# A change to a kernel

A Trainium2 kernel in Tile for eight cores. Each change is traced through the code before it is run; then its result is given, and at the end why.

## The reference

~~~python
import numpy as np
import jax
import jax.numpy as jnp
def _softmax(x, axis=-1):
    return jax.nn.softmax(x, axis=axis)
def _gelu(x):
    return jax.nn.gelu(x, approximate=True)
def _silu(x):
    return jax.nn.silu(x)
def _sigmoid(x):
    return jax.nn.sigmoid(x)
def _layernorm(x, axis=-1, eps=1e-05):
    m = jnp.mean(x, axis=axis, keepdims=True)
    v = jnp.var(x, axis=axis, keepdims=True)
    return (x - m) / jnp.sqrt(v + eps)
def _scatter_add(tgt, idx, src, axis=0):
    return tgt.at[idx].add(src)
def _segment_sum(src, seg, n):
    return jax.ops.segment_sum(src, seg, n)
kernel_name = 'mk_seq_preln_d1_jaxref_r8_77fbf1'
def setup_float32(seed: int=0):
    np.random.seed(seed)
    _w = jnp.asarray
    def _L0_attn_setup():
        import jax, jax.numpy as jnp
        import numpy as np
        N_HEADS = 16
        key = jax.random.key(0)
        ks = jax.random.split(key, 9)
        B, S, D = (2, 256, 256)
        s = 0.02
        return {'X': jax.random.normal(ks[0], (B, S, D), jnp.float32), 'Wq': jax.random.normal(ks[1], (D, D), jnp.float32) * s, 'bq': jax.random.normal(ks[2], (D,), jnp.float32) * s, 'Wk': jax.random.normal(ks[3], (D, D), jnp.float32) * s, 'bk': jax.random.normal(ks[4], (D,), jnp.float32) * s, 'Wv': jax.random.normal(ks[5], (D, D), jnp.float32) * s, 'bv': jax.random.normal(ks[6], (D,), jnp.float32) * s, 'Wo': jax.random.normal(ks[7], (D, D), jnp.float32) * s, 'bo': jax.random.normal(ks[8], (D,), jnp.float32) * s}
    _L0_attn_in = _L0_attn_setup()
    def _L0_ffn_setup():
        import jax, jax.numpy as jnp
        import numpy as np
        K_TOP = 2
        key = jax.random.key(0)
        k0, k1, k2 = jax.random.split(key, 3)
        B, S, D, E, F = (4, 256, 256, 8, 256)
        x = jax.random.normal(k0, (B, S, D), dtype=jnp.float32)
        Wr = jax.random.normal(k1, (D, E), dtype=jnp.float32) * 0.02
        We = jax.random.normal(k2, (E, D, F), dtype=jnp.float32) * 0.02
        be = jnp.zeros((E, F), dtype=jnp.float32)
        return {'x': x, 'Wr': Wr, 'We': We, 'be': be}
    _L0_ffn_in = _L0_ffn_setup()
    _d = {'L0_attn_X': _L0_attn_in['X'], 'L0_attn_Wq': _L0_attn_in['Wq'], 'L0_attn_bq': _L0_attn_in['bq'], 'L0_attn_Wk': _L0_attn_in['Wk'], 'L0_attn_bk': _L0_attn_in['bk'], 'L0_attn_Wv': _L0_attn_in['Wv'], 'L0_attn_bv': _L0_attn_in['bv'], 'L0_attn_Wo': _L0_attn_in['Wo'], 'L0_attn_bo': _L0_attn_in['bo'], 'L0_ffn_Wr': _L0_ffn_in['Wr'], 'L0_ffn_We': _L0_ffn_in['We'], 'L0_ffn_be': _L0_ffn_in['be']}
    _x0 = _d['L0_attn_X']
    _d['L0_attn_X'] = jax.random.normal(jax.random.fold_in(jax.random.key(0), 1), (1, 2048, 256), dtype=_x0.dtype)
    del _x0
    return _d
def reference_float32(L0_attn_X, L0_attn_Wq, L0_attn_bq, L0_attn_Wk, L0_attn_bk, L0_attn_Wv, L0_attn_bv, L0_attn_Wo, L0_attn_bo, L0_ffn_Wr, L0_ffn_We, L0_ffn_be):
    def _L0_attn_ref(X, Wq, bq, Wk, bk, Wv, bv, Wo, bo):
        import jax, jax.numpy as jnp
        import numpy as np
        N_HEADS = 16
        B, S, D = X.shape
        H = N_HEADS
        d_head = D // H
        scale = jnp.asarray(1.0 / np.sqrt(np.sqrt(d_head)), X.dtype)
        Q = (X @ Wq.T + bq).reshape(B, S, H, d_head) * scale
        K = (X @ Wk.T + bk).reshape(B, S, H, d_head) * scale
        V = (X @ Wv.T + bv).reshape(B, S, H, d_head)
        scores = jnp.einsum('bqhd,bkhd->bhqk', Q, K)
        causal = jnp.tril(jnp.ones((S, S), bool))
        scores = jnp.where(causal[None, None], scores, -jnp.inf)
        attn = jax.nn.softmax(scores.astype(jnp.float32), axis=-1).astype(X.dtype)
        out = jnp.einsum('bhqk,bkhd->bqhd', attn, V).reshape(B, S, D)
        return out @ Wo.T + bo
    def _L0_ffn_ref(x, Wr, We, be):
        import jax, jax.numpy as jnp
        import numpy as np
        K_TOP = 2
        logits = jnp.einsum('bsd,de->bse', x, Wr)
        w, sel = jax.lax.top_k(logits, K_TOP)
        w = jax.nn.softmax(w, axis=-1)
        E = We.shape[0]
        gate = jnp.einsum('bsk,bske->bse', w, jax.nn.one_hot(sel, E, dtype=w.dtype))
        out = jnp.zeros(x.shape[:2] + (We.shape[2],), dtype=x.dtype)
        for e in range(E):
            out = out + gate[..., e:e + 1] * (jnp.einsum('bsd,df->bsf', x, We[e]) + be[e])
        return out
    x = L0_attn_X
    x = x + _L0_attn_ref(_layernorm(x, axis=-1), L0_attn_Wq, L0_attn_bq, L0_attn_Wk, L0_attn_bk, L0_attn_Wv, L0_attn_bv, L0_attn_Wo, L0_attn_bo)
    x = x + _L0_ffn_ref(_layernorm(x, axis=-1), L0_ffn_Wr, L0_ffn_We, L0_ffn_be)
    return x
_drawn_inputs = setup_float32
def setup_float32(seed=0):
    import zlib
    import numpy as np
    out = dict(_drawn_inputs(seed))
    spreads = {'L0_ffn_be': (0.0, 0.1)}
    factors = {'L0_attn_Wq': 8.0,
     'L0_attn_bq': 8.0,
     'L0_attn_Wk': 8.0,
     'L0_attn_bk': 8.0,
     'L0_attn_Wv': 4.347,
     'L0_attn_bv': 2.722}
    for name, (base, spread) in spreads.items():
        noise = np.random.default_rng([zlib.crc32(name.encode()), seed]).standard_normal(out[name].shape)
        drawn = base * np.exp(spread * noise) if base else spread * noise
        out[name] = jnp.asarray(drawn.astype(out[name].dtype))
    for name, factor in factors.items():
        out[name] = (out[name] * factor).astype(out[name].dtype)
    return out
def setup_inputs():
    return {k: jnp.asarray(v).astype(jnp.bfloat16) for k, v in setup_float32(0).items()}
def reference(**inputs):
    out = reference_float32(**{k: v.astype(jnp.float32) for k, v in inputs.items()})
    return jax.tree.map(lambda v: v.astype(jnp.bfloat16), out)
~~~

## The kernel

This version passes the check below.

~~~python
import math
from concourse import bass, mybir
from concourse.libnrt import CoreAddress, get_dma_mask_from_physical, logical_to_physical_core_id
F32 = mybir.dt.float32
BF16 = mybir.dt.bfloat16
F16 = mybir.dt.float16
I32 = mybir.dt.int32
ACT = mybir.ActivationFunctionType
ALU = mybir.AluOpType
S, D, H, DH, E = 2048, 256, 16, 16, 8
P = 128
EPS = 1e-5
NEG = -1.0e9
SHIFT = 45.0
DEN_LO, DEN_HI = 1.2e-32, 1.0e33
SAFE = P
def input_shard_spec():
    return {}
def kernel(tc, ins, outs):
    nc = tc.nc
    X = ins["L0_attn_X"][0]
    out = outs[0]
    Wq, Wk, Wv, Wo = (ins["L0_attn_W" + n][:] for n in "qkvo")
    bq, bv, bo = (ins["L0_attn_b" + n][:] for n in "qvo")
    Wr, We, be = (ins["L0_ffn_" + n][:] for n in ("Wr", "We", "be"))
    with (
        tc.sbuf_pool(name="const", bufs=1) as cp,
        tc.sbuf_pool(name="work", bufs=2) as wp,
        tc.psum_pool(name="sc", bufs=2) as scp,
        tc.psum_pool(name="oa", bufs=1) as oap,
        tc.psum_pool(name="wk", bufs=2) as wkp,
    ):
        with tc.manual_schedule():
            body(tc, nc, X, out, (Wq, Wk, Wv, Wo), (bq, bv, bo), (Wr, We, be), cp, wp, scp, oap, wkp)
def body(tc, nc, X, out, attn_w, attn_b, ffn, cp, wp, scp, oap, wkp):
    Wq, Wk, Wv, Wo = attn_w
    bq, bv, bo = attn_b
    Wr, We, be = ffn
    V, A, G, T, SP = nc.vector, nc.scalar, nc.gpsimd, nc.tensor, nc.sync
    A.preload_act_table_set("natural_log_exp_and_others")
    xq = [cp.tile([P, D], BF16, name=f"xq{t}") for t in range(2)]
    xk = [cp.tile([P, 4, D], BF16, name=f"xk{q}") for q in range(4)]
    w_sb = {n: cp.tile([P, 2, D], BF16, name=f"w{n}") for n in "qkvo"}
    bqc = cp.tile([P, 2], BF16, name="bqc")
    bvb = cp.tile([P, D], BF16, name="bvb")
    bo_z = cp.tile([P, D], BF16, name="bo_z")
    wr_sb = cp.tile([P, 2, E], BF16, name="wr_sb")
    we_sb = cp.tile([P, 2, E, D], BF16, name="we_sb")
    be_sb = cp.tile([E, D], BF16, name="be_sb")
    Xk = X.rearrange("(q j p) d -> q p j d", q=4, p=P)
    Xq = X.rearrange("(t p c) d -> c t p d", t=2, c=8)
    def wsrc(w):
        return w.rearrange("(a p) d -> p a d", p=P)
    A.dma_start(out=w_sb["q"][:], in_=wsrc(Wq))
    A.dma_start(out=xk[0][:, 0, :], in_=Xk[0][:, 0, :])
    A.dma_start(out=w_sb["k"][:], in_=wsrc(Wk))
    pid = SP.partition_id()
    SP.dma_start(out=xq[0][:], in_=Xq[bass.ds(pid, 1)][0, 0])
    SP.dma_start(out=bqc[:], in_=bq.rearrange("(a p) -> p a", p=P))
    SP.dma_start(out=xk[0][:, 1:4, :], in_=Xk[0][:, 1:4, :])
    SP.dma_start(out=w_sb["v"][:], in_=wsrc(Wv))
    SP.dma_start(out=xq[1][:], in_=Xq[bass.ds(pid, 1)][0, 1])
    SP.dma_start(out=bvb[:], in_=bv.partition_broadcast(P))
    SP.dma_start(out=xk[1][:], in_=Xk[1])
    SP.dma_start(out=w_sb["o"][:], in_=wsrc(Wo))
    SP.dma_start(out=xk[2][:], in_=Xk[2])
    SP.dma_start(out=xk[3][:], in_=Xk[3])
    SP.dma_start(out=wr_sb[:], in_=Wr.rearrange("(a p) e -> p a e", p=P))
    SP.dma_start(out=be_sb[:], in_=be)
    for a in range(2):
        SP.dma_start(out=we_sb[:, a], in_=We.rearrange("e (a p) f -> a p e f", p=P)[a])
    warm = cp.tile([P, 512], BF16, name="warm")
    G.memset(warm[:], 0.0)
    identf = cp.tile([P, P], F16, name="identf")
    identb = cp.tile([P, P], BF16, name="identb")
    for t in (identb, identf):
        G.memset(t[:], 0.0)
        G.affine_select(out=t[:], in_=t[:], compare_op=ALU.not_equal, fill=1.0, base=0,
                        pattern=[[-1, P]], channel_multiplier=1)
    epst = cp.tile([P, 1], F32, name="epst")
    mhalf = cp.tile([P, 1], F32, name="mhalf")
    half = cp.tile([P, 1], F32, name="half")
    for tile, value in ((epst, EPS), (mhalf, -0.5), (half, 0.5)):
        G.memset(tile[:], value)
    hsel = cp.tile([P, 4, 1], F32, name="hsel")
    G.memset(hsel[:], 1.0)
    for h in range(2):
        sl = slice(64 * h, 64 * h + 64)
        G.affine_select(out=hsel[sl], in_=hsel[sl], compare_op=ALU.is_ge, fill=0.0, base=0,
                        pattern=[[-16, 4], [0, 1]], channel_multiplier=1)
        G.affine_select(out=hsel[sl], in_=hsel[sl], compare_op=ALU.is_ge, fill=0.0, base=15,
                        pattern=[[16, 4], [0, 1]], channel_multiplier=-1)
    bqf = cp.tile([P, 2], F32, name="bqf")
    W0 = P + 8
    mt = cp.tile([P, W0], F32, name="mt")
    kind = cp.tile([P, P], BF16, name="kind")
    qind = cp.tile([P, 4, 16], BF16, name="qind")
    G.memset(mt[:], 0.0)
    G.memset(qind[:], 0.0)
    for h in range(2):
        sl = slice(64 * h, 64 * h + 64)
        G.affine_select(out=mt[sl], in_=mt[sl], compare_op=ALU.is_ge, fill=NEG, base=7,
                        pattern=[[-1, W0]], channel_multiplier=8)
        G.affine_select(out=qind[sl], in_=qind[sl], compare_op=ALU.not_equal, fill=1.0, base=0,
                        pattern=[[0, 4], [-1, 16]], channel_multiplier=1)
    gpid = G.partition_id()
    G.tensor_copy(out=kind[:], in_=mt[:, bass.ds(7 - gpid, P)])
    G.tensor_copy(out=bqf[:], in_=bqc[:])
    vp = [cp.tile([P, 4, H, 32], BF16, name=f"vp{q}") for q in range(4)]
    mine = [cp.tile([P, D], BF16, name=f"mine{t}") for t in range(2)]
    every = [cp.tile([P, 7, D], BF16, name=f"every{t}") for t in range(2)]
    for q in range(2):
        V.memset(vp[q][:, :, :, 16:32], 1.0)
    row0 = cp.tile([P, P], BF16, name="row0")
    ones = cp.tile([P, 1], F16, name="ones")
    G.memset(ones[:], 1.0)
    ok = [cp.tile([P, 4, 4, 1], F16, name=f"ok{t}") for t in range(2)]
    flag = [cp.tile([1, 1], I32, name=f"flag{t}") for t in range(2)]
    wT = {n: cp.tile([P, 2, D], BF16, name=f"wT{n}") for n in "qkvo"}
    def transpose_w(n, eng, early=False):
        if early:
            ps = scp.tile([P, 2, 2, D], BF16, name="sc")[:, 0]
        else:
            ps = wkp.tile([P, 2, D], BF16, name="wk")[:]
        for a in range(2):
            for b in range(2):
                T.transpose(ps[:, b, a * P:(a + 1) * P], w_sb[n][:, a, b * P:(b + 1) * P], identb[:])
        evac(eng, wT[n][:], ps)
    def evac(eng, dst, src):
        if eng is A:
            A.copy(out=dst, in_=src)
        else:
            V.tensor_copy(out=dst, in_=src)
    def stats(*pairs):
        sts = [wp.tile([P, 6], F32, name="st1", bufs=8) for _ in pairs]
        for st, (_, src) in zip(sts, pairs):
            V.bn_stats(out=st[:], in_=src)
        for st, (dst, _) in zip(sts, pairs):
            V.bn_aggr(out=dst, in_=st[:])
    class Norm:
        def __init__(self, n, name):
            self.mv = cp.tile([P, n, 2], F32, name="mv" + name)
            self.r = cp.tile([P, n], F32, name="r" + name)
            self.nm = cp.tile([P, n], F32, name="n" + name)
        def rstd_part(self, lo, hi):
            r = self.r[:, lo:hi]
            G.tensor_scalar(out=r, in0=self.mv[:, lo:hi, 1], scalar1=EPS, scalar2=None, op0=ALU.add)
            G.tensor_tensor(out=r, in0=r, in1=mhalf[:].to_broadcast([P, hi - lo]), op=ALU.pow)
        def nmr(self):
            G.tensor_tensor(out=self.nm[:], in0=self.mv[:, :, 0], in1=self.r[:], op=ALU.mult)
            G.tensor_scalar(out=self.nm[:], in0=self.nm[:], scalar1=-1.0, scalar2=None, op0=ALU.mult)
        def rstd(self, eng=G):
            if eng is G:
                self.rstd_part(0, self.mv.shape[1])
            else:
                A.activation(self.r[:], self.mv[:, :, 1], ACT.Ln, bias=epst[:, 0:1])
                A.activation(self.r[:], self.r[:], ACT.Exp, scale=-0.5)
        def apply(self, eng, i, dst, src):
            if eng is G:
                G.tensor_scalar(out=dst, in0=src, scalar1=self.r[:, i:i + 1], scalar2=self.nm[:, i:i + 1],
                                op0=ALU.mult, op1=ALU.add)
            else:
                eng.tensor_scalar(out=dst, in0=src, scalar1=self.mv[:, i, 0:1], scalar2=self.r[:, i:i + 1],
                                  op0=ALU.subtract, op1=ALU.mult)
    n_first = Norm(2, "f")
    n_k1 = Norm(1, "k01")
    n_k0 = Norm(2, "k0")
    n_q1 = Norm(1, "q1")
    n_k = {q: Norm(4, f"k{q}") for q in (1, 2, 3)}
    xqh = [cp.tile([P, D], F16, name=f"xqh{t}") for t in range(2)]
    xqT = [cp.tile([P, 2, P], F16, name=f"xqT{t}") for t in range(2)]
    qz = [[cp.tile([P, 4, P], F16, name=f"qz{t}{ch}") for ch in range(2)] for t in range(2)]
    def q_T(t):
        ps = wkp.tile([P, 2, P], F16, name="wk")
        for b in range(2):
            T.transpose(ps[:, b, :], xqh[t][:, b * P:(b + 1) * P], identf[:])
        V.tensor_copy(out=xqT[t][:], in_=ps[:])
    def q_proj(t):
        ps = wkp.tile([P, 2, 1, P], F32, name="wk")
        for ch in range(2):
            for b in range(2):
                T.matmul(ps[:, ch, 0, :], lhsT=wT["q"][:, b, ch * P:(ch + 1) * P], rhs=xqT[t][:, b, :],
                         start=(b == 0), stop=(b == 1))
        return ps
    def q_pad(t, ch, ps):
        V.scalar_tensor_tensor(
            out=qz[t][ch][:], in0=ps[:, ch].to_broadcast([P, 4, P]), scalar=bqf[:, ch:ch + 1],
            in1=hsel[:].to_broadcast([P, 4, P]), op0=ALU.add, op1=ALU.mult)
    xh = [[cp.tile([P, D], F16, name=f"xh{j}") for j in range(4 * q, 4 * q + 4)] for q in range(4)]
    xT = [cp.tile([P, 2, 4 * P], F16, name=f"xT{q}") for q in range(4)]
    kT = [cp.tile([P, 2, 4 * P], F16, name=f"kT{q}") for q in range(4)]
    def key_T(q, lo, hi, eng=V):
        n = hi - lo
        ps = wkp.tile([P, 2, n * P], F16, name="wk")
        for i in range(n):
            for b in range(2):
                T.transpose(ps[:, b, i * P:(i + 1) * P], xh[q][lo + i][:, b * P:(b + 1) * P], identf[:])
        evac(eng, xT[q][:, :, lo * P:hi * P], ps[:])
    def key_k(q, ch, lo=0, hi=4, eng=V):
        chs = [ch] if ch is not None else [0, 1]
        n = hi - lo
        ps = wkp.tile([P, len(chs), n * P], F32, name="wk")
        for i, c in enumerate(chs):
            for b in range(2):
                T.matmul(ps[:, i], lhsT=wT["k"][:, b, c * P:(c + 1) * P], rhs=xT[q][:, b, lo * P:hi * P],
                         start=(b == 0), stop=(b == 1))
        evac(eng, kT[q][:, chs[0]:chs[-1] + 1, lo * P:hi * P], ps[:])
    def key_v(q, lo, hi):
        n = hi - lo
        ps = wkp.tile([P, n, H, DH], F32, name="wk")
        for i in range(n):
            for b in range(2):
                T.matmul(ps[:, i], lhsT=xT[q][:, b, (lo + i) * P:(lo + i + 1) * P], rhs=wT["v"][:, b, :],
                         start=(b == 0), stop=(b == 1))
        V.tensor_tensor(
            out=vp[q][:, lo:hi, :, 0:16], in0=ps[:],
            in1=bvb[:].rearrange("p (o h d) -> p o h d", o=1, d=DH).to_broadcast([P, n, H, DH]), op=ALU.add)
    def key_stats(q, lo=0, hi=4):
        stats(*[(n_k[q].mv[:, i, :], xk[q][:, i, :]) for i in range(lo, hi)])
    def key_norm(q):
        n_k[q].rstd(G)
        n_k[q].nmr()
        for i in range(4):
            n_k[q].apply(G, i, xh[q][i][:], xk[q][:, i, :])
    spin_ps = []
    def spin(n, width=512):
        ps = spin_ps[-1]
        for _ in range(n):
            T.matmul(ps[:, 0:width], lhsT=warm[:, 0:P], rhs=warm[:, 0:width], start=True, stop=True,
                     skip_group_check=True)
    spin_ps.append(oap.tile([P, 4, P], F32, name="oacc1")[:].rearrange("p a b -> p (a b)"))
    spin(5)
    stats((n_first.mv[:, 1, :], xk[0][:, 0, :]))
    transpose_w("q", A, True)
    stats((n_first.mv[:, 0, :], xq[0][:]))
    n_first.rstd(A)
    transpose_w("k", A, True)
    spin(2)
    n_first.apply(V, 0, xqh[0][:], xq[0][:])
    n_first.apply(V, 1, xh[0][0][:], xk[0][:, 0, :])
    stats((n_k1.mv[:, 0, :], xk[0][:, 1, :]))
    n_k1.rstd()
    n_k1.nmr()
    n_k1.apply(G, 0, xh[0][1][:], xk[0][:, 1, :])
    q_T(0)
    key_T(0, 0, 1, A)
    stats((n_k0.mv[:, 0, :], xk[0][:, 2, :]))
    spin(2)
    ps_q = q_proj(0)
    q_pad(0, 0, ps_q)
    key_k(0, None, 0, 1, A)
    stats((n_k0.mv[:, 1, :], xk[0][:, 3, :]))
    n_k0.rstd()
    G.memset(bo_z[:], 0.0)
    G.memset(row0[:], 0.0)
    G.memset(row0[0:1, :], 1.0)
    SP.dma_start(out=bo_z[0:1, :], in_=bo.unsqueeze(0))
    spin(2)
    key_T(0, 1, 2, A)
    spin(1)
    ov = out[0].rearrange("(t p c) d -> t p c d", t=2, c=8)
    coll = tc.collective(replica_groups=[list(range(8))], shared_outs=[e[:] for e in every], sems=2)
    opened = []
    def open_gather():
        for t in range(2):
            G.memset(every[t][:], 0.0)
        opened.append(coll.__enter__())
    def send(t):
        (cc,) = opened
        for arm in tc.SwitchCoreId([mybir.EngineType.Pool], n=128):
            rank = arm.logical % 8
            base = arm.logical - rank
            dst = logical_to_physical_core_id(base, arm.node_id_4)
            if rank:
                peer = CoreAddress.from_physical(dst)
                cc.remote_dma(
                    every[t][:, rank - 1, :], mine[t][:], remote_sem=cc.sems[t], pid=peer.pnc,
                    routing_id=peer.rid, dma_engine_mask=get_dma_mask_from_physical(arm.pa.phys, dst))
            else:
                cc.wait_entry_barrier(synchronizes=[every[t][:]])
                inc = 0
                for r in range(1, 8):
                    src = logical_to_physical_core_id(base + r, arm.node_id_4)
                    inc += get_dma_mask_from_physical(src, dst).bit_count()
                cc.wait_inc(cc.sems[t], inc, acquire=[every[t][:]])
    oacc = [oap.tile([P, 4, P], F32, name=f"oacc{t}") for t in range(2)]
    def head_of(g, m):
        return (g // 2) * 8 + 2 * m + (g % 2)
    def one(t, j):
        w = P - max(16 * j - P * t, 0)
        return [(t, j, w, (0, 1))] if w <= 64 else [(t, j, w, (0,)), (t, j, w, (1,))]
    def mix(*blocks):
        return [u for b in blocks for u in b]
    units = mix(*[one(0, j) for j in range(4)], *[one(1, j) for j in range(3)])
    units += mix(one(1, 3), *[one(0, j) for j in range(4, 8)], *[one(1, j) for j in (4, 5, 6, 7, 8, 9, 10, 11, 14, 15, 12, 13)])
    n_u = len(units)
    ptiles = {}
    def scores(u):
        t, j, w, chs = units[u]
        q, jj = divmod(j, 4)
        diag = j >= 8 * t
        ps = scp.tile([P, 2, 512], F32, name="sc")
        for ci, ch in enumerate(chs):
            for rt in range(2):
                rows = slice(64 * rt, 64 * rt + 64)
                o = ps[:, rt, ci * 4 * w:(ci + 1) * 4 * w].rearrange("p (a w) -> p a w", w=w)
                T.matmul(o, lhsT=kT[q][rows, ch, jj * P:(jj + 1) * P], rhs=qz[t][ch][rows, :, P - w:P],
                         start=(ci == 0), stop=not diag, skip_group_check=True)
                if diag:
                    T.matmul(o[:, :, 0:16], lhsT=kind[rows, :], rhs=qind[rows, :, :],
                             start=False, stop=True, skip_group_check=True)
        units_ps[u] = ps
        if u >= 2:
            exps(u)
    units_ps = {}
    def exps(u):
        t, j, w, chs = units[u]
        ps = units_ps.pop(u)
        n = len(chs)
        pt = wp.tile([P, 2, 4 * n * w], BF16, name="pt", bufs=8)
        A.activation(pt[:], ps[:, :, 0:4 * n * w], ACT.Exp, scale=0.25, bias=-SHIFT)
        ptiles[u] = pt
    started = set()
    def pv(u):
        t, j, w, chs = units[u]
        q, jj = divmod(j, 4)
        pt = ptiles.pop(u)
        for ci, ch in enumerate(chs):
            for gi in range(2):
                for m in range(4):
                    rt, a = m // 2, 2 * (m % 2) + gi
                    key = (t, m)
                    lo = ci * 4 * w + a * w
                    T.matmul(oacc[t][32 * m:32 * m + 32, 2 * ch + gi, P - w:P],
                             lhsT=vp[q][:, jj, head_of(2 * ch + gi, m), :], rhs=pt[:, rt, lo:lo + w],
                             start=key not in started, stop=True, skip_group_check=True)
                    started.add(key)
    class Tail:
        def __init__(self, t, tag=""):
            self.t = t
            self.tag = tag
            mk = lambda shape, dt, name: cp.tile(shape, dt, name=f"{name}_{t}{tag}")
            self.tr = {}
            self.oT = mk([P, 2, P], BF16, "oT")
            self.x2 = mk([P, D], F32, "x2")
            self.mv = mk([P, 2], F32, "mv")
            self.rs = mk([P, 1], F32, "rs")
            self.sd = mk([P, 1], F32, "sd")
            self.ve = mk([P, 1], F32, "ve")
            self.x2T = mk([P, 2, P], F16, "x2T")
            self.mx = mk([P, 8], F32, "mx")
            self.sub = mk([P, E + 6], F32, "sub")
            self.top = mk([P, 8], F32, "top")
            self.rep = mk([P, E + 6], F32, "rep")
            G.memset(self.sub[:, E:E + 6], 1.0)
            G.memset(self.top[:, 2:8], 1.0)
            self.el = mk([P, E], F32, "el")
            self.num = mk([P, E], F32, "num")
            self.numS = mk([P, E], F16, "numS")
            self.den = mk([P, 1], F32, "den")
            self.rd = mk([P, 1], F32, "rd")
            self.gT = mk([E, P], F16, "gT")
        def norm(self, b0, b1, tr=None):
            t, n = self.t, b1 - b0
            given = tr is not None
            if not given:
                tr = cp.tile([P, 4, n, 32], F32, name=f"tr{t}{b0}")
            rec = cp.tile([P, 4, n, 1], F32, name=f"rec{t}{b0}{self.tag}")
            on = cp.tile([P, 2, n, 2, 16], BF16, name=f"on{t}{b0}{self.tag}")
            if given:
                pass
            elif n == 4:
                V.transpose(out=tr[:].rearrange("p g b r -> p (g b r)"),
                            in_=oacc[t][:].rearrange("p g q -> p (g q)"))
            else:
                V.transpose(out=tr[:].rearrange("p g b r -> p g (b r)"), in_=oacc[t][:, :, 32 * b0:32 * b1])
            V.reciprocal(out=rec[:], in_=tr[:, :, :, 16:17])
            self.tr[b0] = tr
            for gp in range(2):
                V.tensor_tensor(
                    out=on[:, gp].rearrange("p b g d -> p g b d"), in0=tr[:, 2 * gp:2 * gp + 2, :, 0:16],
                    in1=rec[:, 2 * gp:2 * gp + 2].to_broadcast([P, 2, n, 16]), op=ALU.mult)
            if n == 4:
                V.transpose(out=self.oT[:].rearrange("p g q -> p (g q)"),
                            in_=on[:].rearrange("p h b g d -> p (h b g d)"))
            else:
                V.transpose(out=self.oT[:, :, 32 * b0:32 * b1], in_=on[:].rearrange("p h b g d -> p h (b g d)"))
        def check(self, b0, b1):
            den = self.tr[b0][:, :, :, 16:17]
            dst = ok[self.t][:, :, b0:b1]
            V.scalar_tensor_tensor(out=dst, in0=den, scalar=DEN_HI, in1=den, op0=ALU.min, op1=ALU.is_equal)
            V.scalar_tensor_tensor(out=dst, in0=den, scalar=DEN_LO, in1=dst, op0=ALU.is_ge, op1=ALU.mult)
        def pre_outT(self, pool, name):
            self.psT_t = pool.tile([P, 4, P], F32, name=name)
            self.psT = self.psT_t[:, 0:2]
            for b in range(2):
                sl = slice(b * P, (b + 1) * P)
                T.matmul(self.psT[:, b], lhsT=xqc[self.t][:, sl], rhs=identf[:], start=(b == 0), stop=False,
                         skip_group_check=True)
                T.matmul(self.psT[:, b], lhsT=boc[:, sl], rhs=row0[:], start=False, stop=False,
                         skip_group_check=True)
        def projT(self):
            for b in range(2):
                for gp in range(2):
                    T.matmul(self.psT[:, b], lhsT=woc[:, gp, b * P:(b + 1) * P], rhs=self.oT[:, gp, :],
                             start=False, stop=(gp == 1), skip_group_check=True)
        def evacT(self, eng=V):
            evac(eng, self.x2T[:], self.psT)
        def pre_out(self, ps):
            self.psa = ps
            T.matmul(self.psa, lhsT=identb[:], rhs=xq[self.t][:], start=True, stop=False)
            T.matmul(self.psa, lhsT=row0[:], rhs=bo_z[:], start=False, stop=False)
        def proj(self):
            for gp in range(2):
                T.matmul(self.psa, lhsT=self.oT[:, gp, :], rhs=wT["o"][:, gp, :], start=False, stop=(gp == 1))
        def stat(self):
            stats((self.mv[:], self.psa))
        def keep(self, eng=V):
            evac(eng, self.x2[:], self.psa)
        def rstd(self, eng=G):
            if eng is A:
                A.activation(self.ve[:], self.mv[:, 1:2], ACT.Ln, bias=epst[:, 0:1])
                A.activation(self.rs[:], self.ve[:], ACT.Exp, scale=-0.5)
                A.activation(self.sd[:], self.ve[:], ACT.Exp, scale=0.5)
                return
            G.tensor_scalar(out=self.ve[:], in0=self.mv[:, 1:2], scalar1=EPS, scalar2=None, op0=ALU.add)
            for out, power in ((self.rs, mhalf), (self.sd, half)):
                G.tensor_tensor(out=out[:], in0=self.ve[:], in1=power[:], op=ALU.pow)
        def logits(self):
            ps = wkp.tile([P, 64], F32, name="wk")
            self.psl = ps[:, 0:E]
            self.psg = ps[0:1, 16:32]
            for b in range(2):
                T.matmul(self.psl, lhsT=self.x2T[:, b, :], rhs=wr_sb[:, b, :],
                         start=(b == 0), stop=(b == 1))
            if not self.tag:
                T.matmul(self.psg, lhsT=ones[:], rhs=ok[self.t][:].rearrange("p g b o -> p (g b o)"),
                         start=True, stop=True)
        def guard(self):
            V.tensor_reduce(out=flag[self.t][:], in_=self.psg, op=ALU.min, axis=mybir.AxisListType.X)
        def route_a(self):
            V.max(out=self.mx[:], in_=self.psl)
            V.tensor_scalar(out=self.sub[:, 0:E], in0=self.psl, scalar1=self.mx[:, 0:1], scalar2=None,
                            op0=ALU.subtract)
            V.tensor_scalar(out=self.top[:, 0:2], in0=self.mx[:, 0:2], scalar1=self.mx[:, 0:1], scalar2=None,
                            op0=ALU.subtract)
            V.match_replace(out=self.rep[:], in_to_replace=self.top[:], in_values=self.sub[:], imm_value=2.0)
        def route_b(self):
            A.activation(self.el[:], self.sub[:, 0:E], ACT.Exp, scale=self.rs[:, 0:1])
        def route_c(self):
            V.scalar_tensor_tensor(out=self.num[:], in0=self.rep[:, 0:E], scalar=2.0, in1=self.el[:],
                                   op0=ALU.is_equal, op1=ALU.mult)
            G.tensor_tensor(out=self.numS[:], in0=self.num[:], in1=self.sd[:].to_broadcast([P, E]), op=ALU.mult)
        def route_d(self):
            V.tensor_reduce(out=self.den[:], in_=self.num[:], op=ALU.add, axis=mybir.AxisListType.X)
            V.reciprocal(out=self.rd[:], in_=self.den[:])
            V.tensor_tensor(out=self.rd[:], in0=self.rd[:], in1=self.rs[:], op=ALU.mult)
        def gate_T(self, eng=V, ps=None):
            if ps is None:
                ps = wkp.tile([E, P], F16, name="wk")[:]
            T.transpose(ps, self.numS[:], identf[:])
            evac(eng, self.gT[:], ps)
        def expert_mm(self, ep, ps):
            for b in range(2):
                T.matmul(ps, lhsT=self.x2T[:, b, :],
                         rhs=we_sb[:, b, 2 * ep:2 * ep + 2, :].rearrange("p e f -> p (e f)"),
                         start=(b == 0), stop=(b == 1))
        def bias_mm(self, ps, start=True):
            T.matmul(ps, lhsT=self.gT[:], rhs=be_sb[:], start=start, stop=True)
    woc = cp.tile([P, 2, D], F16, name="woc")
    xqc = [cp.tile([P, D], F16, name=f"xqc{t}") for t in range(2)]
    boc = cp.tile([P, D], F16, name="boc")
    wmv = cp.tile([P, 3, 2], F32, name="wmv")
    nmean = [cp.tile([P, 1], F32, name=f"nmean{t}") for t in range(2)]
    def center_x(t):
        mean = (n_first if t == 0 else n_q1).mv[:, 0, 0:1]
        G.tensor_scalar(out=nmean[t][:], in0=mean, scalar1=-1.0, scalar2=None, op0=ALU.mult)
        G.tensor_scalar(out=xqc[t][:], in0=xq[t][:], scalar1=nmean[t][:, 0:1], scalar2=None, op0=ALU.add)
    def center_w():
        srcs = [wT["o"][:, 0, :], wT["o"][:, 1, :], bo_z[:]]
        stats(*[(wmv[:, i, :], src) for i, src in enumerate(srcs)])
        for i, (dst, src) in enumerate(zip((woc[:, 0, :], woc[:, 1, :], boc[:]), srcs)):
            V.tensor_scalar(out=dst, in0=src, scalar1=wmv[:, i, 0:1], scalar2=None, op0=ALU.subtract)
    tails = [Tail(0), Tail(1)]
    t0, t1 = tails
    def projT_of(tl):
        tl.pre_outT(oap, "oacc0")
        tl.projT()
        tl.evacT()
    def proj_of(tl):
        tl.pre_out(wkp.tile([P, D], F32, name="wk")[:])
        tl.proj()
        tl.stat()
        tl.keep()
    def logits_of(tl):
        tl.logits()
        tl.route_a()
        if not tl.tag:
            tl.guard()
    def gates_of(tl):
        tl.route_b()
        tl.route_c()
        tl.route_d()
    def bias_of(tl):
        ps = wkp.tile([P, D], F32, name="wk")
        tl.bias_mm(ps[:])
        if tl.t and tl.tag:
            V.tensor_tensor(out=gsum[0], in0=ps[:], in1=tl.acc[:], op=ALU.add)
            V.tensor_copy(out=t1.rd[:], in_=tl.rd[:])
            V.tensor_copy(out=t1.x2[:], in_=tl.x2[:])
            return
        nxt = wp.tile([P, D], F32, name="acc")
        V.tensor_tensor(out=nxt[:], in0=ps[:], in1=tl.acc[:], op=ALU.add)
        V.scalar_tensor_tensor(out=mine[tl.t][:], in0=nxt[:], scalar=tl.rd[:, 0:1], in1=tl.x2[:],
                               op0=ALU.mult, op1=ALU.add)
    def expert_of(tl, ep):
        ps_t = oap.tile([P, 4, P], F32, name=f"oacc{1 - tl.t if tl.tag else 0}")
        ps = ps_t[:].rearrange("p a b -> p (a b)").rearrange("p (e f) -> p e f", f=D)
        tl.expert_mm(ep, ps.rearrange("p e f -> p (e f)"))
        for k in range(2):
            e = 2 * ep + k
            nxt = wp.tile([P, D], F32, name="acc")
            if e == 0:
                V.tensor_scalar(out=nxt[:], in0=ps[:, k, :], scalar1=tl.num[:, 0:1], scalar2=None, op0=ALU.mult)
            else:
                V.scalar_tensor_tensor(out=nxt[:], in0=ps[:, k, :], scalar=tl.num[:, e:e + 1], in1=tl.acc[:],
                                       op0=ALU.mult, op1=ALU.add)
            tl.acc = nxt
    def exact(t):
        with tc.sbuf_pool(name=f"exact{t}", bufs=1) as xp:
            exact_body(t, xp)
    def exact_body(t, xp):
        wide = (t + 1) * 1024
        mtx = xp.tile([P, wide + 8], F32, name=f"mtx{t}")
        mask = xp.tile([P, wide], F32, name=f"mask{t}")
        G.memset(mtx[:], 0.0)
        G.affine_select(out=mtx[:], in_=mtx[:], compare_op=ALU.is_ge, fill=NEG, base=7 + 1024 * t,
                        pattern=[[-1, wide + 8]], channel_multiplier=8)
        G.tensor_copy(out=mask[:], in_=mtx[:, bass.ds(7 - gpid, wide)])
        qa = xp.tile([P, 2, 4, P], F16, name=f"qa{t}")
        for ch in range(2):
            G.tensor_copy(out=qa[:, ch], in_=qz[t][ch][:])
        tr = cp.tile([P, 4, 4, 32], F32, name=f"trx{t}")
        scx = scp.tile([P, 2, 512], F32, name="sc")
        with tc.For_i(0, 2) as ch:
            with tc.For_i(0, 2) as gi:
                qs = xp.tile([P, 2, 1, P], F16, name=f"qs{t}")
                ks = xp.tile([P, 1, wide], F16, name=f"ks{t}")
                vs = xp.tile([P, wide // P, 1, 4, 1, 32], BF16, name=f"vs{t}")
                for i in range(2):
                    G.tensor_copy(out=qs[:, i], in_=qa[:, bass.ds(ch, 1), bass.ds(2 * i + gi, 1), :])
                for i in range(wide // 512):
                    G.tensor_copy(out=ks[:, :, 512 * i:512 * i + 512], in_=kT[i][:, bass.ds(ch, 1), :])
                    G.tensor_copy(
                        out=vs[:, 4 * i:4 * i + 4],
                        in_=vp[i][:].rearrange("p j (h m l) d -> p j h m l d", h=2, m=4)[
                            :, :, bass.ds(ch, 1), :, bass.ds(gi, 1), :])
                acc = oap.tile([P, 4, P], F32, name=f"oacc{1 - t}")
                for m in range(4):
                    rt = m // 2
                    rows = slice(64 * rt, 64 * rt + 64)
                    sx = xp.tile([P, wide], F32, name=f"sx{t}")
                    for i in range(t + 1):
                        ps = scx
                        for k in range(2):
                            T.matmul(ps[:, k], lhsT=qs[rows, m % 2, 0, :],
                                     rhs=ks[rows, 0, 512 * (2 * i + k):512 * (2 * i + k + 1)], start=True, stop=True)
                        V.tensor_tensor(
                            out=sx[:, 1024 * i:1024 * i + 1024], in0=ps[:].rearrange("p a b -> p (a b)"),
                            in1=mask[:, 1024 * i:1024 * i + 1024], op=ALU.add)
                    top = xp.tile([P, 1], F32, name="topx")
                    V.tensor_reduce(out=top[:], in_=sx[:], op=ALU.max, axis=mybir.AxisListType.X)
                    V.tensor_scalar(out=top[:], in0=top[:], scalar1=-0.25, scalar2=None, op0=ALU.mult)
                    px = xp.tile([P, wide], BF16, name=f"px{t}")
                    A.activation(px[:], sx[:], ACT.Exp, scale=0.25, bias=top[:, 0:1])
                    for i in range(wide // 512):
                        ps = wkp.tile([P, 4, P], BF16, name="wk")
                        for k in range(4):
                            T.transpose(ps[:, k], px[:, 512 * i + P * k:512 * i + P * k + P], identb[:])
                        pT = xp.tile([P, 4, P], BF16, name="pTx")
                        V.tensor_copy(out=pT[:], in_=ps[:])
                        for k in range(4):
                            T.matmul(acc[32 * m:32 * m + 32, 0, :],
                                     lhsT=vs[:, 4 * i + k, 0, m, 0, :], rhs=pT[:, k],
                                     start=(i == 0 and k == 0), stop=True, skip_group_check=True)
                V.transpose(out=tr[:, bass.ds(2 * ch + gi, 1)].rearrange("p g b r -> p (g b r)"), in_=acc[:, 0, :])
        tl = Tail(t, "x")
        tl.norm(0, 4, tr)
        tl.pre_outT(oap, f"oacc{1 - t}")
        tl.projT()
        tl.evacT()
        proj_of(tl)
        tl.rstd()
        logits_of(tl)
        gates_of(tl)
        for ep in range(4):
            expert_of(tl, ep)
        tl.gate_T()
        bias_of(tl)
    five = (mybir.EngineType.SP, mybir.EngineType.PE, mybir.EngineType.DVE, mybir.EngineType.Activation, mybir.EngineType.Pool)
    safe_of = {}
    gsum = []
    def load_flag(t):
        safe_of[t] = nc.values_load(flag[t][:], engines=five, min_val=0, max_val=P)
    def fallback(t):
        safe = safe_of[t]
        with tc.If(safe >= SAFE, preferred_fallthrough_block=False) as is_safe:
            pass
        with is_safe.Else():
            exact(t)
    bg = {}
    def at(p, f, *a):
        bg.setdefault(p, []).append((f, a))
    def q1_proj():
        ps = q_proj(1)
        q_pad(1, 0, ps)
        q_pad(1, 1, ps)
    def key_norm1(lo, hi):
        for i in range(lo, hi):
            n_k[1].apply(V, i, xh[1][i][:], xk[1][:, i, :])
    for p, steps in {
        0: [(key_stats, 1, 0, 2), (n_k[1].rstd_part, 0, 2)],
        1: [(q1_proj,), (key_stats, 1, 2, 4), (n_k[1].rstd_part, 2, 4)],
        2: [(key_norm1, 0, 2)],
        3: [(key_v, 0, 2, 4), (key_norm1, 2, 4), (key_stats, 2), (key_norm, 2)],
        4: [(key_T, 1, 0, 2), (key_T, 1, 2, 4)],
        5: [(key_k, 1, None, 0, 2), (key_stats, 3), (key_norm, 3), (center_x, 0), (center_x, 1)],
        6: [(key_v, 1, 0, 2), (key_k, 1, None, 2, 4)],
        7: [(key_v, 1, 2, 4), (key_T, 2, 0, 2)],
        8: [(key_T, 2, 2, 4), (transpose_w, "o", V)],
        9: [(key_k, 2, None, 0, 2), (t0.norm, 0, 4), (center_w,), (t0.check, 0, 4)],
        10: [(projT_of, t0), (proj_of, t0)],
        11: [(t0.rstd,), (key_k, 2, None, 2, 4), (logits_of, t0)],
        12: [(key_v, 2, 0, 2), (key_T, 3, 2, 4), (t0.route_b,)],
        13: [(key_k, 3, None, 2, 4), (t0.route_c,), (t0.route_d,), (key_T, 3, 0, 2)],
        14: [(t0.gate_T,), (expert_of, t0, 0), (key_k, 3, None, 0, 2)],
        15: [(expert_of, t0, 1), (key_v, 2, 2, 4)],
        16: [(expert_of, t0, 2), (key_v, 3, 2, 4)],
        17: [(expert_of, t0, 3), (key_v, 3, 0, 2), (bias_of, t0), (load_flag, 0)],
        18: [(t1.norm, 0, 2)],
    }.items():
        for f, *a in steps:
            at(p, f, *a)
    scores(0)
    exps(0)
    q_pad(0, 1, ps_q)
    key_k(0, None, 1, 2)
    spin(1)
    scores(1)
    exps(1)
    for i in (2, 3):
        n_k0.apply(V, i - 2, xh[0][i][:], xk[0][:, i, :])
    stats((n_q1.mv[:, 0, :], xq[1][:]))
    n_q1.rstd()
    for q in (2, 3):
        G.memset(vp[q][:, :, :, 16:32], 1.0)
    open_gather()
    scores(2)
    key_T(0, 2, 4)
    transpose_w("v", V)
    spin(1)
    scores(3)
    key_k(0, 0, 2, 4)
    key_k(0, 1, 2, 4)
    n_q1.apply(V, 0, xqh[1][:], xq[1][:])
    key_v(0, 0, 2)
    q_T(1)
    for p in range(n_u // 2):
        for u in (2 * p + 2, 2 * p + 3):
            if 4 <= u < n_u:
                scores(u)
        for u in ((), (0, 1), (2, 3), (), (4, 5, 6, 7), (8, 9, 10, 11))[p] if p < 6 else (2 * p, 2 * p + 1):
            pv(u)
        for f, a in bg.pop(p, []):
            f(*a)
    t1.pre_outT(oap, "oacc0")
    t1.pre_out(scp.tile([P, 2, 512], F32, name="sc")[:, 0, 0:D])
    t1.norm(2, 4)
    fallback(0)
    send(0)
    SP.dma_start(out=ov[0][:, 0:1], in_=mine[0][:].rearrange("p (o d) -> p o d", o=1))
    SP.dma_start(out=ov[0][:, 1:8], in_=every[0][:])
    t1.projT()
    t1.proj()
    t1.check(0, 2)
    t1.check(2, 4)
    t1.evacT(A)
    t1.stat()
    t1.rstd(A)
    t1.keep(A)
    spin_ps.append(wkp.tile([P, 512], F32, name="wk")[:])
    spin(2)
    t1.logits()
    def bank(ps):
        return ps.rearrange("p (e f) -> p e f", f=D)
    pse = []
    for ep in range(4):
        if ep == 2:
            ps = oap.tile([P, 4, P], F32, name="oacc0")[:].rearrange("p a b -> p (a b)")
        elif ep == 1:
            ps = scp.tile([P, 2, 512], F32, name="sc")[:, 0]
        else:
            ps = wkp.tile([P, 512], F32, name="wk")[:]
        pse.append(bank(ps))
        if ep == 3:
            t1.route_a()
            t1.guard()
            t1.route_b()
            t1.route_c()
        t1.expert_mm(ep, ps)
    gsum.append(oap.tile([P, 4, P], F32, name="oacc1")[:].rearrange("p a b -> p (a b)")[:, 0:D])
    tmp = [cp.tile([P, D], BF16, name=f"tmp{e}") for e in range(E)]
    t1.gate_T(A, scp.tile([P, 2, 1024], F16, name="sc")[0:E, 0, 0:P])
    t1.bias_mm(gsum[0])
    for k in range(4):
        ea, ev = (0, 1, 4, 5)[k], (2, 3, 6, 7)[k]
        A.activation(tmp[ea][:], pse[ea // 2][:, ea % 2, :], ACT.Copy, scale=t1.num[:, ea:ea + 1])
        V.tensor_scalar(out=tmp[ev][:], in0=pse[ev // 2][:, ev % 2, :], scalar1=t1.num[:, ev:ev + 1], scalar2=None,
                        op0=ALU.mult)
        for e in (ea, ev):
            T.matmul(gsum[0], lhsT=identb[:], rhs=tmp[e][:], start=False, stop=(e == 7), skip_group_check=True)
    load_flag(1)
    t1.route_d()
    fallback(1)
    V.scalar_tensor_tensor(out=mine[1][:], in0=gsum[0], scalar=t1.rd[:, 0:1], in1=t1.x2[:],
                           op0=ALU.mult, op1=ALU.add)
    send(1)
    coll.__exit__(None, None, None)
    SP.dma_start(out=ov[1][:, 0:1], in_=mine[1][:].rearrange("p (o d) -> p o d", o=1))
    SP.dma_start(out=ov[1][:, 1:8], in_=every[1][:])
~~~

## The check

Each version is built for the chip and then run in the instruction-level simulator with its race detector on. The run must end, and the outputs must be finite and agree with the reference within bounds. A version can fail by a data race, a semaphore race, a deadlock, NaN or inf, wrong values, a read of memory that it has not written, or a refusal by the build. The simulator fills memory that was never written with NaN and refuses most reads of bytes that still belong to an earlier tile. Tile gives a tile its slot at its first write; tiles of one tag take their slots in the order in which the code first writes them, while other ready work may be reordered; a deadlock over slots is found when the kernel is built.

## Change 1, to the kernel above

~~~diff
--- before.py
+++ after.py
@@ -46,7 +46,8 @@
     bo_z = cp.tile([P, D], BF16, name="bo_z")
     wr_sb = cp.tile([P, 2, E], BF16, name="wr_sb")
     we_sb = cp.tile([P, 2, E, D], BF16, name="we_sb")
-    be_sb = cp.tile([E, D], BF16, name="be_sb")
+    be_sb = cp.tile([2 * E, D], BF16, name="be_sb")
+    sel = cp.tile([2 * E, E, P], F16, name="sel")
     Xk = X.rearrange("(q j p) d -> q p j d", q=4, p=P)
     Xq = X.rearrange("(t p c) d -> c t p d", t=2, c=8)
     def wsrc(w):
@@ -66,7 +67,7 @@
     SP.dma_start(out=xk[2][:], in_=Xk[2])
     SP.dma_start(out=xk[3][:], in_=Xk[3])
     SP.dma_start(out=wr_sb[:], in_=Wr.rearrange("(a p) e -> p a e", p=P))
-    SP.dma_start(out=be_sb[:], in_=be)
+    SP.dma_start(out=be_sb[0:E], in_=be)
     for a in range(2):
         SP.dma_start(out=we_sb[:, a], in_=We.rearrange("e (a p) f -> a p e f", p=P)[a])
     warm = cp.tile([P, 512], BF16, name="warm")
@@ -82,6 +83,7 @@
     half = cp.tile([P, 1], F32, name="half")
     for tile, value in ((epst, EPS), (mhalf, -0.5), (half, 0.5)):
         G.memset(tile[:], value)
+    G.memset(be_sb[:], 0.0)
     hsel = cp.tile([P, 4, 1], F32, name="hsel")
     G.memset(hsel[:], 1.0)
     for h in range(2):
@@ -261,10 +263,14 @@
     ov = out[0].rearrange("(t p c) d -> t p c d", t=2, c=8)
     coll = tc.collective(replica_groups=[list(range(8))], shared_outs=[e[:] for e in every], sems=2)
     opened = []
+    def zero_slots(t):
+        G.memset(every[t][:], 0.0)
     def open_gather():
-        for t in range(2):
-            G.memset(every[t][:], 0.0)
         opened.append(coll.__enter__())
+    def selectors():
+        G.memset(sel[:], 0.0)
+        G.affine_select(out=sel[:], in_=sel[:], compare_op=ALU.not_equal, fill=1.0, base=-E,
+                        pattern=[[-1, E], [0, P]], channel_multiplier=1)
     def send(t):
         (cc,) = opened
         for arm in tc.SwitchCoreId([mybir.EngineType.Pool], n=128):
@@ -356,10 +362,11 @@
             G.memset(self.top[:, 2:8], 1.0)
             self.el = mk([P, E], F32, "el")
             self.num = mk([P, E], F32, "num")
-            self.numS = mk([P, E], F16, "numS")
+            self.ng = 2 * E if not t and not tag else E
+            self.numS = mk([P, self.ng], F16, "numS")
             self.den = mk([P, 1], F32, "den")
             self.rd = mk([P, 1], F32, "rd")
-            self.gT = mk([E, P], F16, "gT")
+            self.gT = mk([self.ng, P], F16, "gT")
         def norm(self, b0, b1, tr=None):
             t, n = self.t, b1 - b0
             given = tr is not None
@@ -433,10 +440,9 @@
             for b in range(2):
                 T.matmul(self.psl, lhsT=self.x2T[:, b, :], rhs=wr_sb[:, b, :],
                          start=(b == 0), stop=(b == 1))
-            if not self.tag:
-                T.matmul(self.psg, lhsT=ones[:], rhs=ok[self.t][:].rearrange("p g b o -> p (g b o)"),
-                         start=True, stop=True)
         def guard(self):
+            T.matmul(self.psg, lhsT=ones[:], rhs=ok[self.t][:].rearrange("p g b o -> p (g b o)"),
+                     start=True, stop=True)
             V.tensor_reduce(out=flag[self.t][:], in_=self.psg, op=ALU.min, axis=mybir.AxisListType.X)
         def route_a(self):
             V.max(out=self.mx[:], in_=self.psl)
@@ -450,14 +456,16 @@
         def route_c(self):
             V.scalar_tensor_tensor(out=self.num[:], in0=self.rep[:, 0:E], scalar=2.0, in1=self.el[:],
                                    op0=ALU.is_equal, op1=ALU.mult)
-            G.tensor_tensor(out=self.numS[:], in0=self.num[:], in1=self.sd[:].to_broadcast([P, E]), op=ALU.mult)
+            G.tensor_tensor(out=self.numS[:, 0:E], in0=self.num[:], in1=self.sd[:].to_broadcast([P, E]), op=ALU.mult)
+            if self.ng > E:
+                G.tensor_copy(out=self.numS[:, E:self.ng], in_=self.num[:])
         def route_d(self):
             V.tensor_reduce(out=self.den[:], in_=self.num[:], op=ALU.add, axis=mybir.AxisListType.X)
             V.reciprocal(out=self.rd[:], in_=self.den[:])
             V.tensor_tensor(out=self.rd[:], in0=self.rd[:], in1=self.rs[:], op=ALU.mult)
         def gate_T(self, eng=V, ps=None):
             if ps is None:
-                ps = wkp.tile([E, P], F16, name="wk")[:]
+                ps = wkp.tile([self.ng, P], F16, name="wk")[:]
             T.transpose(ps, self.numS[:], identf[:])
             evac(eng, self.gT[:], ps)
         def expert_mm(self, ep, ps):
@@ -466,7 +474,7 @@
                          rhs=we_sb[:, b, 2 * ep:2 * ep + 2, :].rearrange("p e f -> p (e f)"),
                          start=(b == 0), stop=(b == 1))
         def bias_mm(self, ps, start=True):
-            T.matmul(ps, lhsT=self.gT[:], rhs=be_sb[:], start=start, stop=True)
+            T.matmul(ps, lhsT=self.gT[:], rhs=be_sb[0:self.ng], start=start, stop=True, skip_group_check=True)
     woc = cp.tile([P, 2, D], F16, name="woc")
     xqc = [cp.tile([P, D], F16, name=f"xqc{t}") for t in range(2)]
     boc = cp.tile([P, D], F16, name="boc")
@@ -526,6 +534,28 @@
                 V.scalar_tensor_tensor(out=nxt[:], in0=ps[:, k, :], scalar=tl.num[:, e:e + 1], in1=tl.acc[:],
                                        op0=ALU.mult, op1=ALU.add)
             tl.acc = nxt
+    gb = cp.tile([P, E, 1, P], F16, name="gb")
+    xg = cp.tile([P, E, 2, P], F16, name="xg")
+    t0_ps = []
+    def gates_over_rows(lo):
+        ps = wkp.tile([P, 4, 1, P], F32, name="wk")
+        for e in range(lo, lo + 4):
+            T.matmul(ps[:, e - lo, 0], lhsT=sel[:, e], rhs=t0.gT[:], start=True, stop=True)
+        V.tensor_copy(out=gb[:, lo:lo + 4], in_=ps[:])
+    def gate_inputs(lo):
+        for e in range(lo, lo + 4):
+            G.tensor_tensor(out=xg[:, e], in0=t0.x2T[:], in1=gb[:, e].to_broadcast([P, 2, P]), op=ALU.mult)
+    def gated_bias():
+        t0_ps.append(oap.tile([P, 4, P], F32, name="oacc0")[:].rearrange("p a b -> p (a b)")[:, 0:D])
+        t0.bias_mm(t0_ps[0])
+    def gated_experts(lo):
+        for e in range(lo, lo + 4):
+            for b in range(2):
+                T.matmul(t0_ps[0], lhsT=xg[:, e, b, :], rhs=we_sb[:, b, e, :], start=False,
+                         stop=(e == E - 1 and b == 1), skip_group_check=True)
+    def gated_sum():
+        V.scalar_tensor_tensor(out=mine[0][:], in0=t0_ps[0], scalar=t0.rd[:, 0:1], in1=t0.x2[:],
+                               op0=ALU.mult, op1=ALU.add)
     def exact(t):
         with tc.sbuf_pool(name=f"exact{t}", bufs=1) as xp:
             exact_body(t, xp)
@@ -619,25 +649,25 @@
         for i in range(lo, hi):
             n_k[1].apply(V, i, xh[1][i][:], xk[1][:, i, :])
     for p, steps in {
-        0: [(key_stats, 1, 0, 2), (n_k[1].rstd_part, 0, 2)],
-        1: [(q1_proj,), (key_stats, 1, 2, 4), (n_k[1].rstd_part, 2, 4)],
-        2: [(key_norm1, 0, 2)],
-        3: [(key_v, 0, 2, 4), (key_norm1, 2, 4), (key_stats, 2), (key_norm, 2)],
+        0: [(key_stats, 1, 0, 2), (n_k[1].rstd_part, 0, 2), (zero_slots, 1)],
+        1: [(q1_proj,), (key_stats, 1, 2, 4), (n_k[1].rstd_part, 2, 4), (open_gather,), (selectors,)],
+        2: [(key_v, 0, 2, 4), (key_norm1, 0, 2)],
+        3: [(key_norm1, 2, 4), (key_stats, 2), (key_norm, 2)],
         4: [(key_T, 1, 0, 2), (key_T, 1, 2, 4)],
         5: [(key_k, 1, None, 0, 2), (key_stats, 3), (key_norm, 3), (center_x, 0), (center_x, 1)],
-        6: [(key_v, 1, 0, 2), (key_k, 1, None, 2, 4)],
-        7: [(key_v, 1, 2, 4), (key_T, 2, 0, 2)],
-        8: [(key_T, 2, 2, 4), (transpose_w, "o", V)],
-        9: [(key_k, 2, None, 0, 2), (t0.norm, 0, 4), (center_w,), (t0.check, 0, 4)],
+        6: [(key_v, 1, 0, 2), (key_k, 1, None, 2, 4), (transpose_w, "o", V)],
+        7: [(key_v, 1, 2, 4), (center_w,), (key_T, 2, 0, 2)],
+        8: [(key_T, 2, 2, 4), (key_k, 2, None, 0, 2)],
+        9: [(t0.norm, 0, 4), (t0.check, 0, 4), (key_v, 2, 0, 2)],
         10: [(projT_of, t0), (proj_of, t0)],
         11: [(t0.rstd,), (key_k, 2, None, 2, 4), (logits_of, t0)],
-        12: [(key_v, 2, 0, 2), (key_T, 3, 2, 4), (t0.route_b,)],
-        13: [(key_k, 3, None, 2, 4), (t0.route_c,), (t0.route_d,), (key_T, 3, 0, 2)],
-        14: [(t0.gate_T,), (expert_of, t0, 0), (key_k, 3, None, 0, 2)],
-        15: [(expert_of, t0, 1), (key_v, 2, 2, 4)],
-        16: [(expert_of, t0, 2), (key_v, 3, 2, 4)],
-        17: [(expert_of, t0, 3), (key_v, 3, 0, 2), (bias_of, t0), (load_flag, 0)],
-        18: [(t1.norm, 0, 2)],
+        12: [(key_v, 2, 2, 4), (t0.route_b,), (key_T, 3, 2, 4)],
+        13: [(t0.route_c,), (key_k, 3, None, 2, 4), (t0.route_d,), (t0.gate_T,)],
+        14: [(gates_over_rows, 0), (gate_inputs, 0), (gates_over_rows, 4), (gate_inputs, 4)],
+        15: [(key_v, 3, 2, 4), (key_T, 3, 0, 2), (gated_bias,)],
+        16: [(gated_experts, 0), (key_k, 3, None, 0, 2)],
+        17: [(gated_experts, 4), (key_v, 3, 0, 2), (gated_sum,), (load_flag, 0)],
+        18: [(t1.norm, 0, 2), (t1.check, 0, 2)],
     }.items():
         for f, *a in steps:
             at(p, f, *a)
@@ -654,7 +684,7 @@
     n_q1.rstd()
     for q in (2, 3):
         G.memset(vp[q][:, :, :, 16:32], 1.0)
-    open_gather()
+    zero_slots(0)
     scores(2)
     key_T(0, 2, 4)
     transpose_w("v", V)
@@ -673,23 +703,21 @@
             pv(u)
         for f, a in bg.pop(p, []):
             f(*a)
+    spin_ps.append(wkp.tile([P, 512], F32, name="wk")[:])
     t1.pre_outT(oap, "oacc0")
     t1.pre_out(scp.tile([P, 2, 512], F32, name="sc")[:, 0, 0:D])
     t1.norm(2, 4)
+    spin(5)
     fallback(0)
     send(0)
     SP.dma_start(out=ov[0][:, 0:1], in_=mine[0][:].rearrange("p (o d) -> p o d", o=1))
     SP.dma_start(out=ov[0][:, 1:8], in_=every[0][:])
+    t1.proj()
     t1.projT()
-    t1.proj()
-    t1.check(0, 2)
+    t1.stat()
+    t1.evacT(A)
     t1.check(2, 4)
-    t1.evacT(A)
-    t1.stat()
     t1.rstd(A)
-    t1.keep(A)
-    spin_ps.append(wkp.tile([P, 512], F32, name="wk")[:])
-    spin(2)
     t1.logits()
     def bank(ps):
         return ps.rearrange("p (e f) -> p e f", f=D)
@@ -704,21 +732,27 @@
         pse.append(bank(ps))
         if ep == 3:
             t1.route_a()
+            t1.route_b()
+            t1.keep(A)
+            t1.route_c()
             t1.guard()
-            t1.route_b()
-            t1.route_c()
         t1.expert_mm(ep, ps)
     gsum.append(oap.tile([P, 4, P], F32, name="oacc1")[:].rearrange("p a b -> p (a b)")[:, 0:D])
     tmp = [cp.tile([P, D], BF16, name=f"tmp{e}") for e in range(E)]
-    t1.gate_T(A, scp.tile([P, 2, 1024], F16, name="sc")[0:E, 0, 0:P])
-    t1.bias_mm(gsum[0])
+    gT_ps = scp.tile([P, 2, 1024], F16, name="sc")[0:E, 0, 0:P]
+    T.transpose(gT_ps, t1.numS[:], identf[:])
     for k in range(4):
         ea, ev = (0, 1, 4, 5)[k], (2, 3, 6, 7)[k]
         A.activation(tmp[ea][:], pse[ea // 2][:, ea % 2, :], ACT.Copy, scale=t1.num[:, ea:ea + 1])
         V.tensor_scalar(out=tmp[ev][:], in0=pse[ev // 2][:, ev % 2, :], scalar1=t1.num[:, ev:ev + 1], scalar2=None,
                         op0=ALU.mult)
+        if k == 0:
+            A.copy(out=t1.gT[:], in_=gT_ps)
         for e in (ea, ev):
-            T.matmul(gsum[0], lhsT=identb[:], rhs=tmp[e][:], start=False, stop=(e == 7), skip_group_check=True)
+            T.matmul(gsum[0], lhsT=identb[:], rhs=tmp[e][:], start=(k == 0 and e == ea), stop=(e == 7),
+                     skip_group_check=True)
+        if k == 1:
+            t1.bias_mm(gsum[0], start=False)
     load_flag(1)
     t1.route_d()
     fallback(1)
~~~

### Trace

1. Hunks in order.
 - `be_sb` grows to [16, 256] BF16; new `sel` [16, 8, 128] F16.
 - The SP load of `be` goes to `be_sb[0:E]`.
 - New `G.memset(be_sb[:], 0.0)` after the constant memsets.
 - `zero_slots(t)` split from `open_gather`; new `selectors`.
 - `numS` and `gT` of tail 0 become 16 wide through `ng`.
 - The `psg` matmul moves from `logits` to `guard`.
 - `route_c` copies `num` into the upper half of `numS`; `gate_T` and `bias_mm` use `ng`.
 - New `gb`, `xg`, `gates_over_rows`, `gate_inputs`, `gated_bias`, `gated_experts`, `gated_sum` (tags wk and oacc0).
 - The background table is reordered; `zero_slots(0)` replaces `open_gather()`.
 - The end of the kernel: spin tile earlier, `proj` before `projT`, `keep` later, `bias_mm` at k == 1, `gsum` started by the first identity matmul.

2. `sel`. Who writes it, and is the one in the right row? `G.memset(sel[:], 0.0)`, then `affine_select` with base -8, pattern [[-1, 8], [0, 128]], channel multiplier 1: the expression is p - 8 - e, and the fill 1.0 lands where it is 0. For e = 0 that is partition 8, for e = 3 partition 11, for e = 7 partition 15. `T.matmul(ps[:, e - lo, 0], lhsT=sel[:, e], rhs=t0.gT[:])` has K = 16 and picks row 8 + e of `gT`, which is `num` of expert e, on all 128 partitions. `selectors` runs at p = 1 and the use is at p = 14. Sound.

3. Tail 0's gate. `numS[:, 0:E]` holds num·sd and `numS[:, 8:16]` holds num, both written by G at p = 13 before `gate_T`. The transpose gives [16, 128] in F16 to an F16 PSUM tile, and all 16 rows of `gT` are evacuated. `gate_inputs` multiplies SBUF operands only on G (`x2T`, `gb`, `xg`), so no GpSimd PSUM access arises.

4. `t0_ps`. `bias_mm` at p = 15 runs with start=True over 256 columns of oacc0, then 16 matmuls add with start=False: (e, b) = (0,0) first, (3,1) last of the first call, (7,1) stop. oacc0's earlier users are the PV accumulator, read by `t0.norm` at p = 9, and `projT_of` at p = 10. Does another start clear the bank in between? `t1.pre_outT(oap, "oacc0")` comes after `gated_sum` of p = 17, so the tag order holds.

5. Schedule, by counting units: t = 0, j 0..3 are 0–7; t = 1, j 0..3 are 8–15; t = 0, j 4..7 are 16–19; t = 1, j 4..11 are 20–35; j = 14, 15, 12, 13 are 36–39. So there are 20 trips.
 - First: `key_v(0,2,4)` at p = 2, read by `pv` of units 4–7 at p = 4.
 - Middle: `key_k(2,0,2)` at p = 8, scores of unit 28 at p = 13; `key_v(2,0,2)` at p = 9, `pv(28)` at p = 14. `t0.norm` follows `pv(19)` at p = 9.
 - Last: `key_T(3,0,2)` at p = 15, `key_k` at p = 16, scores of units 38, 39 at p = 18; `key_v(3,0,2)` at p = 17, `pv` at p = 19. `t1.norm(0,2)` and its check at p = 18 need queries 0–63; unit 35 (w = 80) was done at p = 17, and j = 14, 15 touch only the last 32 queries.
 Every producer precedes its reader.

6. `open_gather` at p = 1. Are both shared tiles zeroed beforehand? `zero_slots(0)` runs before the loop, `zero_slots(1)` at p = 0, and `coll.__enter__()` after both. `send` still finds `opened`.

7. `guard`. The `psg` matmul with start=True lies in the bank of `psl`. By the Trainium skill's PSUM page a first matmul clears written bits, not data, and `psl` is already complete and read by `route_a`. `ok` for tail 1 is written by both checks before `guard`. The tagged tails never call `guard`. The fourth expert's wk tile takes the slot of the logits tile after `guard`, since `t1.expert_mm(3)` is issued after it.

8. sc slots at the end. `psa` is held until `keep(A)` at ep == 3. `scx` inside the branch takes the other slot, ep == 1 reuses that one, and `gT_ps` needs the `psa` slot; `keep` stands before it in the code. No cycle. `psa` is read by `stat`, then by `keep`, and `x2` is only used at the end.

9. `gsum`. k = 0, e = 0: start=True over 256 columns; e = 2 adds. k = 1: e = 1, 3 add, then `bias_mm(start=False)`, whose `gT` was copied by ScalarE at k = 0. k = 3 ends with e = 7. The sum is complete.

10. `be_sb`. Who writes each row, in which order? The code order is `SP.dma_start(out=be_sb[0:E], in_=be)`, in the load block, and later, after the `epst` memsets, `G.memset(be_sb[:], 0.0)`. The memset covers all 16 rows, rows 0–7 included. These two overlap in bytes, so the tracked write-after-write dependency makes the Pool memset wait for the DMA's completion. That rules out a race, but the later write wins: rows 0–7 become 0.0 and the loaded `be` is erased. Is there a later load? The diff prints none, and the rest of the kernel only reads `be_sb` in `bias_mm`. Does the memset's wait hang? The load needs nothing from Pool, so it only delays Pool.

11. Effect. `bias_mm` of tails 0 and 1 and of the exact tails multiplies by zeros. The reference adds `gate * be[e]`, and the setup sets `L0_ffn_be` to 0.1 times normal noise. With two gates that sum to 1, the missing term is about 0.07 to 0.1 per element, beside outputs of order 1, in every row of all cores. That is finite and far above bf16 rounding. NaN does not arise, since zeros are written values.

12. Space and legality. `sel` 2 KiB, `gb` 2 KiB, `xg` 4 KiB per partition are small growth. The new `skip_group_check` covers the open group.

13. Weighing. The reordered schedule, slots and accumulation close. The one finding, the memset after the load of `be`, is certain on every schedule, because tracked dependencies preserve code order. The forecast is finite outputs missing the expert bias.

Verdict before the run: it gives wrong values (chance of passing: 4 in 100).

### Result

The version gave wrong values.

~~~text
AssertionError: relative error 6.662067e-02 > 2e-2
assert 0.06662066531202701 < 0.02
~~~

## Trying a fix

Step 10 found this fault. The relative error 6.662067e-02 against the bound 2e-2 fits the expert bias missing from every row. `G.memset(be_sb[:], 0.0)` has to precede the load of rows `0:E` in the code, leaving only the padding rows zero.

~~~diff
--- before.py
+++ after.py
@@ -68,4 +68,5 @@
     SP.dma_start(out=xk[3][:], in_=Xk[3])
     SP.dma_start(out=wr_sb[:], in_=Wr.rearrange("(a p) e -> p a e", p=P))
+    G.memset(be_sb[:], 0.0)
     SP.dma_start(out=be_sb[0:E], in_=be)
     for a in range(2):
@@ -84,5 +85,4 @@
     for tile, value in ((epst, EPS), (mhalf, -0.5), (half, 0.5)):
         G.memset(tile[:], value)
-    G.memset(be_sb[:], 0.0)
     hsel = cp.tile([P, 4, 1], F32, name="hsel")
     G.memset(hsel[:], 1.0)
~~~

The load is now the later write to rows 0-7, so the bias survives, and rows 8-15 keep the zeros that the 16-row product of tail 0 needs. The tracked overlap makes the load wait for a Pool memset that depends on nothing, so no cycle arises, and no space is added. The remaining risk is a smaller value error in the gated sum of tail 0 hidden behind the missing bias; its arithmetic closes on reading. Chance of passing: 93 in 100.

The patched version passed the check.

The run confirms the repair in the simulator; the patched version was not run on a chip. The patch cures the fault: the bias load is now the last writer of rows 0 to 7. That load, and the `we_sb` loads behind it on the same queue, now come after a Pool memset that waits for nothing. Right after the tile's allocation would serve as well. Both edits were tested together.

## Why change 1 failed

Of two overlapping writes the one that stands later in the code wins: Tile's write-after-write tracking keeps their order, so it rules out the race and thereby makes the loss certain. Before the change `be_sb` had `E` rows, the load wrote all of them, and no memset touched the tile. A chip would be harmed too (not run): the same ordered program erases the bias there.

The trace in hindsight. The forecast was right. Step 10 decided it, by asking which of the two overlapping writes of rows 0 to 7 comes last; step 11 gave the size.

Step 7 holds: for both tails `route_a` stands before `guard` in the code, so `psl` is complete and read when the `psg` matmul starts. Recounts agree with steps 2 and 5: 40 units, 20 trips, unit 28 scored at p = 13 and consumed at p = 14, `sel` row 8 + e.

The patched version, which differs from the failing one only in the memset's place, settles the doubts about the reordered schedule, the sc slots at the end, `gsum` and `t0_ps` for the simulator; it does not settle them for a chip. No output shown says whether the exact branch ran.

To carry over. When a change widens a tile and adds a memset of the whole tile to fill the new rows, check that the memset stands before the load of the old rows in code order, since Tile orders the overlap but keeps whichever write comes later.
